# A change to a kernel

A Trainium2 kernel in raw Bass. Each change is traced through the code before it is run; then its result is given, and at the end why.

## The inputs

From the reference program:

~~~python
kernel_name = 'mk_xattn_seq_d4_seqx_r4_0947b1'
~~~

The reference program's inputs, by name, type and shape:

~~~text
x: float32 [4, 512, 256]
ctx_1024: float32 [4, 512, 256]
mask_BxSxS_ik0: int32 [4, 512, 512]
mask_BxSxS2_if1: int32 [4, 512, 512]
mask_BxSxS2_ik0: int32 [4, 512, 512]
L0_xattn_Wq1: float32 [16, 256, 16]
L0_xattn_Wk1: float32 [16, 256, 16]
L0_xattn_Wv1: float32 [16, 256, 16]
L0_xattn_Wq2: float32 [16, 256, 16]
L0_xattn_Wk2: float32 [16, 256, 16]
L0_xattn_Wv2: float32 [16, 256, 16]
L0_xattn_ln1_g: float32 [256]
L0_xattn_ln1_b: float32 [256]
L0_xattn_ln2_g: float32 [256]
L0_xattn_ln2_b: float32 [256]
L0_xattn_ln3_g: float32 [256]
L0_xattn_ln3_b: float32 [256]
L0_xattn_fc1_w: float32 [256, 256]
L0_xattn_fc1_b: float32 [256]
L0_xattn_fc2_w: float32 [256, 256]
L0_xattn_fc2_b: float32 [256]
L1_xattn_norm1_w: float32 [256]
L1_xattn_norm2_w: float32 [256]
L1_xattn_norm3_w: float32 [256]
L1_xattn_sa_wq: float32 [256, 256]
L1_xattn_sa_wk: float32 [256, 256]
L1_xattn_sa_wv: float32 [256, 256]
L1_xattn_sa_wo: float32 [256, 256]
L1_xattn_ca_wq: float32 [256, 256]
L1_xattn_ca_wk: float32 [256, 256]
L1_xattn_ca_wv: float32 [256, 256]
L1_xattn_ca_wo: float32 [256, 256]
L1_xattn_gate_w: float32 [8, 256]
L1_xattn_exp_w1: float32 [8, 1024, 256]
L1_xattn_exp_w2: float32 [8, 256, 1024]
L1_xattn_sh_w1: float32 [1024, 256]
L1_xattn_sh_w2: float32 [256, 1024]
L2_xattn_sa_wq: float32 [256, 256]
L2_xattn_sa_bq: float32 [256]
L2_xattn_sa_wk: float32 [256, 256]
L2_xattn_sa_bk: float32 [256]
L2_xattn_sa_wv: float32 [256, 256]
L2_xattn_sa_bv: float32 [256]
L2_xattn_sa_wo: float32 [256, 256]
L2_xattn_sa_bo: float32 [256]
L2_xattn_ca_wq: float32 [256, 256]
L2_xattn_ca_bq: float32 [256]
L2_xattn_ca_wk: float32 [256, 256]
L2_xattn_ca_bk: float32 [256]
L2_xattn_ca_wv: float32 [256, 256]
L2_xattn_ca_bv: float32 [256]
L2_xattn_ca_wo: float32 [256, 256]
L2_xattn_ca_bo: float32 [256]
L2_xattn_ff_w1: float32 [256, 1024]
L2_xattn_ff_b1: float32 [1024]
L2_xattn_ff_w2: float32 [1024, 256]
L2_xattn_ff_b2: float32 [256]
L2_xattn_ln1_g: float32 [256]
L2_xattn_ln1_b: float32 [256]
L2_xattn_ln2_g: float32 [256]
L2_xattn_ln2_b: float32 [256]
L2_xattn_ln3_g: float32 [256]
L2_xattn_ln3_b: float32 [256]
L3_xattn_Wq: float32 [256, 256]
L3_xattn_bq: float32 [256]
L3_xattn_Wk: float32 [256, 256]
L3_xattn_bk: float32 [256]
L3_xattn_Wv: float32 [256, 256]
L3_xattn_bv: float32 [256]
L3_xattn_gamma: float32 [256]
L3_xattn_beta: float32 [256]
~~~

## The kernel

This version passes the check below. Parts that the changes do not touch are left out, as marked.

~~~python
from contextlib import ExitStack
import concourse.bass as bass
from concourse import mybir
F32 = mybir.dt.float32
F32R = mybir.dt.float32r
BF16 = mybir.dt.bfloat16
I32 = mybir.dt.int32
U32 = mybir.dt.uint32
ALU = mybir.AluOpType
ACT = mybir.ActivationFunctionType
AX = mybir.AxisListType
B, S, D = 4, 512, 256
P = 128
KB = D // P
QT = S // P
NT = B * QT
E, HID = 8, 4 * D
HB = HID // P
SLOTS = 512
G = SLOTS // P
GS = 2 * G
BIG = float(2 ** 66)
# ... lines 23 to 26 left out
class Stage:
    def __init__(self, name, dk=16, causal=False, mask=None, length=False, kv="self", rms=False,
                 wo=False, bias=False, ln=True, eps=1e-5):
        self.name, self.dk, self.causal, self.mask, self.length = name, dk, causal, mask, length
# ... lines 31 to 35 left out
        self.halves = QT * self.couples
# ... lines 37 to 44 left out
ATT = [
    Stage("L0 self", causal=True, length=True),
    Stage("L0 cross", length=True, kv="mctx"),
    Stage("L1 self", mask=0, rms=True, wo=True, ln=False),
    Stage("L1 cross", mask=1, kv="ctx", rms=True, wo=True, ln=False),
    Stage("L2 self", mask=2, wo=True, bias=True),
    Stage("L2 cross", mask=1, kv="ctx", wo=True, bias=True),
# ... lines 52 to 56 left out
class Feed:
    def __init__(self, hb):
# ... lines 59 to 62 left out
        self.ahead = 2
FEED = {"f2": Feed(HB)}
ORDER = ["a0", "a1", "f0", "a2", "a3", "moe", "a4", "a5", "f2", "a6"]
BLOCKS = [["a0", "a1", "a2", "a3"], ["moe"], ["a4", "a5"], ["f2"], ["a6"]]
class Signal:
    def __init__(self, sem, per, unit=1, after=None):
        self.sem, self.per, self.unit, self.base = sem, per, unit, {}
        total = self.start = 1 if unit == 1 else 0
        for st in ORDER:
            self.base[st] = total
            total += (per.get(st, 0) * B + (after or {}).get(st, 0)) * unit
        self.total = total
    def at(self, st, b, k):
        b, off = b if isinstance(b, tuple) else (b, 0)
        per = self.per.get(st, 0) * self.unit
        return b * per + (self.base[st] + off * per + k * self.unit)
class Tally:
    def __init__(self, sem, unit=1):
        self.sem, self.unit, self.count, self.value = sem, unit, 0, {}
# ... lines 82 to 84 left out
    def at(self, *key):
        return self.sem, self.value.get(key, 0)
# ... lines 87 to 89 left out
def timetable(a):
    h, out = a.halves, []
# ... lines 92 to 95 left out
    for u in range(QT):
        out += [(u * h + 1, "oT", 0, u - 1), (u * h, "stack", 0, u + 3),
# ... lines 98 to 100 left out
    out += [(1, "maskld", 1, 0), (9, "maskcv", 1, 0),
            (10, "maskld", 1, 1), (14, "maskcv", 1, 1)]
# ... lines 103 to 108 left out
    out += [(9, "fx", -1, 0), (10, "fx", -1, 1), (13, "fh", -1, 0), (15, "fh", -1, 1)]
    out += [(18 + 2 * qt, "fy", -1, qt) for qt in range(QT)] + [(19 + 2 * qt, "fl", -1, qt) for qt in range(QT)]
    out += [(0, "wload", 0, 0), (1, "wscale", 0, 0), (2 * h + 3, "rawload", 0, 0)]
    return out
RAW = {"a0": "f0", "a2": "moe", "a4": "f2"}
def wanted(work, a, st, b):
    n = int(st[1:])
    return {"ot": a.wo, "y": a.wo, "ln": a.ln, "len": a.length, "qz": a.length, "pen": a.length, "maskld": a.mask is not None,
            "maskcv": a.mask is not None, "mT": a.mask is not None, "cnld": a.kv == "mctx",
            "c": a.kv == "mctx", "kvld": a.kv == "ctx", "tokens": a.rms or a.length, "norms": a.rms,
            "fx": n == 1, "fh": n == 1, "fy": n == 1, "fl": n == 1,
            "wload": b == 1 and 1 <= n < len(ATT) - 1, "wscale": b == 2 and n < len(ATT) - 1,
            "rawload": b == 2 and st in RAW}.get(work, True)
def schedule(stages, base):
    units = [(st, b) for st in stages for b in range(B)]
    end = base + len(units)
    halves = ATT[int(stages[0][1:])].halves
    couples = halves // QT
    for j in range(4 * base - 6, 4 * end + 2):
        m, u = divmod(j, 4)
        def there(g):
            return base <= g // 4 < end
        beside = {}
        for st in stages:
            for t, work, ahead, n in timetable(ATT[int(st[1:])]):
                beside.setdefault(t, []).append((st, work, ahead, n))
        for h in range(halves):
            if there(j):
                yield ("ST", j, h)
            if there(j + 2):
                yield ("S", j + 2, h)
            if there(j):
                yield ("exp", j, h)
            for of, work, ahead, n in beside.get(u * halves + h, []):
                if work in ("oT", "stack", "split", "m", "mrows"):
                    if of == stages[0] and there(4 * m + n):
                        yield (work, 4 * m + n, 0)
                    continue
                k = m + ahead
                if base <= k < end:
                    st, b = units[k - base]
                    if st == of and wanted(work, ATT[int(st[1:])], st, b):
                        yield (work, k, n)
            kb = h // couples - 1
            if h % couples == 0:
                if kb >= 0 and there(j):
                    yield ("PV", j, kb)
                if kb < 0 and there(j - 1):
                    yield ("PV", j - 1, QT - 1)
RINGED = {"x": "AD", "c": "AD", "q": "DD", "k": "DD", "V": "AA", "len": "AA", "m": "AA", "on": "DDDD",
          "ot": "AAAA", "y": "DDDD", "mT": "AAAA", "fx": "AD", "fh": "AA", "fy": "DDDD"}
def build(nc, io, ctx):
    def sb(name, shape, dt):
        return ctx.enter_context(nc.sbuf_tensor(name, shape, dt))
    def sem(name):
        return ctx.enter_context(nc.semaphore(name))
# ... lines 165 to 173 left out
    att = {f"a{n}": s for n, s in enumerate(ATT)}
    X = sb("X", [P, NT, D], F32)
# ... lines 176 to 223 left out
    c_hi = tally("c_hi")
    c_split = tally("c_split")
    c_stack = [tally(f"c_stack{n}", 16) for n in range(4)]
    c_mrows = [tally("c_mrows0", 16), tally("c_mrows1", 16)]
    c_keep = tally("c_keep")
    c_squares = tally("c_squares")
    c_sums = tally("c_sums")
    c_normed = tally("c_normed")
    c_cn = tally("c_cn", 16)
    c_cs = tally("c_cs")
# ... lines 234 to 239 stand in the diff
    c_pen = tally("c_pen")
    c_mean = tally("c_mean")
    c_root = tally("c_root")
    c_centred = tally("c_centred")
    c_done = tally("c_done")
    c_out = tally("c_out", 16)
    c_var = signal("c_var", feed=QT)
    c_rstd = signal("c_rstd", feed=QT)
    c_xh = signal("c_xh", feed=QT)
    c_xout = signal("c_xout", feed=QT)
# ... lines 250 to 299 left out
    m_sum = [sem(f"m_sum{b}") for b in range(B)]
    m_x = sem("m_x")
    spread_rows = nc.dram_tensor("moe_tokens", (NT * P, D), F32).ap()
    total = nc.dram_tensor("moe_total", ((NT + 2) * P, D), F32).ap()
    def tile(b, qt):
        return X[:, bass.ds(times(b, QT, qt), 1), :].rearrange("p o d -> p (o d)")
    x_done = {}
    def wait_x(eng, st, b):
        before = ORDER[ORDER.index(st) - 1]
        if st == "a0":
            eng.wait_ge(*((c_x0, 16) if type(b) is int and b == 0 else (c_x, 16)))
        elif before == "moe":
            eng.wait_ge(m_x, b + 1)
        elif before in FEED:
# ... lines 314 to 324 left out
    def gain(pool, st, b, qt, gamma, beta):
        pool.wait_ge(c_xh.sem, c_xh.at(st, b, qt + 1))
        pool.tensor_tensor(xh[:, qt % 2, :], xh[:, qt % 2, :], gamma, ALU.mult)
# ... lines 328 to 335 left out
    def centre(dve, st, b, qt):
# ... lines 337 to 339 left out
        dve.tensor_scalar(xh[:, r, :], y[:, r, :], mv[:, r, 0:1], rstd[:, r, :], ALU.subtract,
                          ALU.mult).then_inc(c_xh.sem, 1)
    def load_feed(sp, st):
        if st == "moe":
            sp.dma_start(raw[:, :], io["moew"][E:E + 1, :, :].rearrange("o p n -> (o p) n")).then_inc(c_raw, 16)
            return
        hb = D // P if st == "f0" else HB
        sp.dma_start(wcolf[:, 0:hb], io[f"{st}col"]).then_inc(c_rawb, 16)
        sp.dma_start(wrowf[:, :, :], io[f"{st}row"]).then_inc(c_rawb, 16)
        sp.dma_start(raw[:, 0:hb * P * 2 * KB], io[f"{st}w"]).then_inc(c_raw, 16)
    def attention_block(mem, stages):
        def sb(name, shape, dt):
            return mem.enter_context(nc.sbuf_tensor(f"{name}_{stages[0]}", shape, dt))
        base = sum(B * len(s) for s in BLOCKS[:BLOCKS.index(stages)] if s[0][0] == "a")
# ... lines 354 to 359 stand in the diff
        number = sum(s[0][0] == "a" for s in BLOCKS[:BLOCKS.index(stages)])
        xs = sb("xs", [P, QT, D], F32)
        xT = sb("xT", [P, KB, S], F32)
        kvT = sb("kvT", [P, KB, S], F32)
        parts = sb("parts", [P, KB, 4, S], F32R)
        high, low = {"q": 1, "k": 2}, {"q": 0, "k": 3}
        stacks = sb("stacks", [P, GS, 2, S], F32R)
        Q, K = stacks[:, :, 0, :], stacks[:, :, 1, :]
        narrow = sb("narrow", [64, 2, S], F32R)
        mrow, fixed = narrow[0:8, :, :], narrow[32:64, :, :].bitcast(F32)
# ... lines 370 to 372 left out
        probT = sb("probT", [P, 2, group, S], F32)
        oT = sb("oT", [P, G, S], F32)
# ... lines 375 to 377 left out
        if masked:
            ints = sb("ints", [P, QT, D], F32)
            maski = ints[:, :, :].rearrange("p q d -> p (q d)").bitcast(I32).rearrange("p (q n) -> p q n", q=2)
            maskb = sb("maskb", [P, 2, QT, S], BF16)
# ... lines 382 to 392 left out
        x2T = xs[:, :, :].rearrange("p q d -> p (q d)").rearrange("p (k n) -> p k n", k=KB)
        hT = [o[:, :, :].rearrange("p r d -> p (r d)"), oTn[:, :, :, :].rearrange("p r k n -> p (r k n)")]
        block = mem.enter_context(nc.Block())
        work = list(schedule(stages, base))
        ring, turns = {}, []
        for kind, j, n in work:
# ... lines 399 to 402 left out
            elif kind in RINGED:
                ring[kind, j, n] = len(turns)
                by = "D" if kind == "V" and att[units[j][0]].bias else RINGED[kind][n]
# ... lines 406 to 411 left out
        def fresh(j):
            m = j // 4
            return length and not att[units[m][0]].length and att[units[m - 1][0]].length
        def stack_transfers(j):
            return 9 if att[units[j // 4][0]].length or fresh(j) else 7
        for kind, j, n in work:
# ... lines 418 to 422 left out
            if kind == "oT":
# ... lines 424 to 428 left out
            if kind == "stack":
                for _ in range(stack_transfers(j)):
                    c_stack[j % 4].mark(j)
            if kind == "mrows":
                for _ in range(2):
                    c_mrows[j % 2].mark(j)
            if kind == "tokens":
                a = att[units[j][0]]
                if a.length:
                    c_keep.mark(j)
                if a.kv == "mctx":
                    c_cs.mark(j)
                if a.rms:
                    c_squares.mark(j)
            if kind == "norms":
                c_sums.mark(j)
                c_normed.mark(j)
            if kind == "cnld":
# ... lines 447 to 453 stand in the diff
            if kind == "mT" and n == QT - 1:
                for _ in range(2):
                    c_swap.mark(j)
            if kind == "qz":
                c_qz.mark(j, n)
            if kind == "pen":
                c_pen.mark(j, n)
            if kind == "ln":
                c_mean.mark(j, n)
                c_root.mark(j, n)
                c_centred.mark(j, n)
                c_done.mark(j, n)
                x_done[(*units[j], n)] = c_done.at(j, n)
                if last and n == QT - 1:
                    c_out.mark(j)
            if kind == "fl":
                c_mean.mark("f0", j, n)
                c_root.mark("f0", j, n)
                c_centred.mark("f0", j, n)
                c_done.mark("f0", j, n)
                x_done["f0", units[j][1], n] = c_done.at("f0", j, n)
            if kind == "y" and not att[units[j][0]].ln:
                x_done[(*units[j], n)] = c_rD.at("y", j, n)
        def scores_bank(j, h):
            return SB[((j - 4 * base) * halves + h) % 2]
        def halves_before(j, h, n):
            return divmod(j * halves + h - n, halves)
# ... lines 481 to 488 stand in the diff
                sp.dma_start(wcol[:, k, :], io[f"col{n}"]).then_inc(c_w[k], 16)
                sp.dma_start(wrow[:, k, :, :], io[f"row{n}"]).then_inc(c_w[k], 16)
            def same(src, count):
                return src.unsqueeze(1).to_broadcast([src.shape[0], count, src.shape[1]])
            def stack(j):
                m, u = divmod(j, 4)
                blk = u // 2
                done = c_stack[j % 4].sem
                sp.wait_ge(*c_hi.at("k", m, blk))
                sp.wait_ge(*c_rD.at("k", m, blk))
                if j >= 4 * base + 4:
                    sp.wait_ge(*c_st.at(j - 4, halves - 1))
# ... lines 501 to 507 left out
                if att[units[m][0]].length:
# ... lines 509 to 523 left out
                                 mrow[4 * t:4 * t + 4, j % 2, :].bitcast(F32)).then_inc(done, 16)
            if first:
                tokens = io["x"].rearrange("b (q p) d -> p (b q) d", p=P)
                sp.dma_start(X[:, 0:QT, :], tokens[:, 0:QT, :]).then_inc(c_x0, 16)
                sp.dma_start(identf[:, :], io["identf"]).then_inc(c_first, 16)
                weights(0)
                for dst, name in ((identb, "identb"), (causal, "causal"), (iota, "iota"), (gw, "gw"),
                                  (iota8, "iota8"), (norm3, "norm3")):
                    sp.dma_start(dst[(slice(None),) * len(dst.shape)], io[name]).then_inc(c_const, 16)
                sp.dma_start(X[:, QT:NT, :], tokens[:, QT:NT, :]).then_inc(c_x, 16)
                weights(1)
# ... lines 535 to 543 stand in the diff
                         same(fixed[0:2, 1 if length else 0, :], GS)).then_inc(c_static, 16)
            sp.wait_ge(c_static, 48 * (number + 1))
            for kind, j, n in work:
                if kind == "stack":
                    stack(j)
                if kind == "mrows":
                    minimum_rows(j)
                if kind == "kvld":
                    _, b, _, _ = stage_of(j)
                    sp.wait_ge(*c_ring.at("V", j - 1, 1))
                    sp.dma_start(kvT[:, :, :], io["ctxT"][b:b + 1, :, :, :]
                                 .rearrange("o p k n -> (o p) k n")).then_inc(c_kv.sem, 16)
                if kind == "cnld":
                    _, b, _, _ = stage_of(j)
                    sp.wait_ge(*c_ring.at("c", j - 1, 1))
# ... lines 559 to 570 stand in the diff
                        sp.wait_ge(*c_stack[3].at(4 * j - 1))
                    for r in range(2):
                        sp.dma_start(maskS[64 * r:64 * r + 64, j % 2, :, :],
                                     maskT[64 - 64 * r:128 - 64 * r, j % 2, :, :]).then_inc(c_swap.sem, 16)
                if kind == "wload":
                    st, b, _, _ = stage_of(j)
                    before = ORDER[ORDER.index(st) - 1]
                    sp.wait_ge(*x_done[f"a{int(st[1:]) - 1}", B - 1, QT - 1])
                    weights(int(st[1:]) + 1)
                if kind == "rawload":
                    st, _, _, _ = stage_of(j)
                    if st == "a0":
                        sp.wait_ge(m_cleared, 32)
                    if st == "a2":
                        sp.wait_ge(*c_rD.at("fy", base + 7, QT - 1))
                    load_feed(sp, RAW[st])
                if kind == "ln" and last and n == QT - 1:
                    _, b, _, _ = stage_of(j)
                    for t in range(QT):
                        sp.wait_ge(*c_done.at(j, t))
                    sp.dma_start(io["out"][b:b + 1, :, :].rearrange("o (q p) d -> p (o q) d", p=P),
                                 X[:, b * QT:(b + 1) * QT, :]).then_inc(c_out.sem, 16)
# ... lines 593 to 595 left out
        def _(pool):
            def scale(n):
                a, k = ATT[n], n % 2
                wait_weights(pool, n)
                wq = wt[:, k, :, WQ:WK]
                pool.tensor_scalar(wq, wq, -a.dk ** -0.5, None, ALU.mult)
                pool.tensor_scalar(wcol[:, k, 0:KB], wcol[:, k, 0:KB], -a.dk ** -0.5, None, ALU.mult)
# ... lines 603 to 621 left out
            def first_query(j, blk):
# ... lines 623 to 627 left out
                pool.tensor_tensor(qz[:, blk, :, :], parts[:, blk, 1::-1, 0:1].bitcast(F32).to_broadcast([P, 2, 32]),
                                   selz[:, :].unsqueeze(1).to_broadcast([P, 2, 32]), ALU.mult).then_inc(c_qz.sem, 1)
            def lengths(j, blk):
# ... lines 631 to 633 left out
                pool.tensor_scalar(energy[:, blk, :], energy[:, blk, :], 0.0, -1.0, ALU.is_equal, ALU.mult)
# ... lines 635 to 646 left out
                pool.tensor_scalar(lens[:, blk, 2:3], lens[:, blk, 1:2], 0.0, BIG, ALU.mult, ALU.add)
                pool.drain()
                if j > base:
                    before = 4 * (j - 1) + 2 * blk + 1
                    pool.wait_ge(*c_stack[before % 4].at(before))
                pool.tensor_scalar(pen[:, blk, :], iota[0:8, :], lens[:, blk, 0:1], lens[:, blk, 2:3], ALU.is_ge, ALU.mult)\
                    .then_inc(c_pen.sem, 1)
            for kind, j, n in work:
# ... lines 655 to 658 left out
                if kind == "wscale":
                    st, _, _, _ = stage_of(j)
                    scale(int(st[1:]) + 1)
                if kind == "tokens":
                    st, b, a, _ = stage_of(j)
                    tiles = X[:, b * QT:(b + 1) * QT, :]
                    if a.rms:
# ... lines 666 to 668 left out
                        pool.tensor_tensor(xs[:, :, :], tiles, tiles, ALU.mult).then_inc(c_squares.sem, 1)
                    if a.kv == "mctx":
                        pool.wait_ge(*c_keep.at(j))
                        pool.wait_ge(*c_cn.at(j))
                        pool.tensor_tensor(cn[:, :, :], cn[:, :, :], keep[:, 1, b * QT:(b + 1) * QT].unsqueeze(2)
                                           .to_broadcast([P, QT, D]), ALU.mult).then_inc(c_cs.sem, 1)
                if kind == "norms":
                    st, b, a, _ = stage_of(j)
                    pool.wait_ge(*c_sums.at(j))
                    pool.tensor_tensor(rs4[:, :], ms[:, :], minus_half[:, :], ALU.pow)
                    pool.drain()
                    pool.tensor_tensor(xs[:, :, :], X[:, b * QT:(b + 1) * QT, :],
# ... lines 681 to 689 stand in the diff
                    r = n % 2
                    key = (j, n) if kind == "ln" else ("f0", j, n)
                    gamma, beta = (wrow[:, k, 2, :], wrow[:, k, 3, :]) if kind == "ln" else (wrowf[:, 1, :], wrowf[:, 2, :])
                    if kind == "fl" and j == base + 4 and n == 0:
                        pool.wait_ge(c_rawb, 32)
                    pool.wait_ge(*c_mean.at(*key))
                    pool.tensor_tensor(ve[:, r, :], mv[:, r, 1:2], eps_of[a.eps], ALU.add)
                    pool.drain()
                    pool.tensor_tensor(rstd[:, r, :], ve[:, r, :], minus_half[:, 0:1], ALU.pow)\
                        .then_inc(c_root.sem, 1)
                    pool.wait_ge(*c_centred.at(*key))
                    pool.tensor_tensor(xh[:, r, :], xh[:, r, :], gamma, ALU.mult)
# ... lines 702 to 704 left out
        def _(pe):
# ... lines 706 to 710 left out
            def key_scores(j, h):
                m, u = divmod(j, 4)
                _, _, a, _ = stage_of(m)
# ... lines 714 to 718 left out
                for e in range(2):
                    rows, g = a.place(u, 2 * p + e)
                    last = pe.matmul(scores_bank(j, h)[:, e, q0:S], K[rows, g, kb * P:(kb + 1) * P],
                                     Q[rows, g, q0:S], start=True, stop=not (a.causal or a.mask is not None))
                if not (a.causal or a.mask is not None):
                    last.then_inc(c_st.sem, 1)
            def key_penalties(j, h):
                m, u = divmod(j, 4)
                _, _, a, _ = stage_of(m)
                kb, _ = divmod(h, couples)
                q0 = a.since(kb)
                if a.mask is not None and u == 0 and h == 0:
                    pe.wait_ge(*c_rA.at("mT", m, QT - 1))
                    pe.wait_ge(*c_swap.at(m))
                for e in range(2):
# ... lines 734 to 736 left out
                    if a.mask is not None:
# ... lines 738 to 741 left out
                if a.causal or a.mask is not None:
                    last.then_inc(c_st.sem, 1)
            def query_scores(j, n):
                m, u = divmod(j, 4)
                _, _, a, _ = stage_of(m)
# ... lines 747 to 763 left out
            def outputs(j, kb):
                m, u = divmod(j, 4)
                _, _, a, _ = stage_of(m)
# ... lines 767 to 773 left out
                for x in range(group):
                    c = (u * group + x) * slot
                    last = pe.matmul(OB[x * slot:(x + 1) * slot, q0:S], V[:, m % 2, kb, c:c + slot],
                                     probT[:, kb % 2, x, q0:S], start=(kb == 0), stop=(kb == QT - 1))
# ... lines 778 to 782 left out
            for kind, j, n in work:
# ... lines 784 to 791 left out
                if kind not in RINGED:
                    continue
                bank_free(kind, j, n)
                out = bank(kind, j, n)
                if kind == "m":
# ... lines 797 to 801 left out
                    continue
                st, b, a, k = stage_of(j)
                if kind == "x":
# ... lines 805 to 809 left out
                    for qt in range(QT):
                        src = xs[:, qt, :] if a.rms else X[:, b * QT + qt, :]
# ... lines 812 to 839 left out
                if kind == "mT":
                    if n == 0:
                        pe.wait_ge(*c_maskb.at(j, 1))
                    for qt in range(QT):
                        last = pe.matmul(out[:, qt * P:(qt + 1) * P], maskb[:, j % 2, qt, n * P:(n + 1) * P],
# ... lines 845 to 852 left out
                if kind == "fx":
                    if n == 0:
                        pe.wait_ge(*c_done.at(j, QT - 1))
                    for qt in range(QT):
                        last = pe.transpose(out[:, qt * P:(qt + 1) * P], X[:, b * QT + qt, n * P:(n + 1) * P],
# ... lines 858 to 872 left out
                if kind == "on":
                    pe.wait_ge(*c_oT.at(4 * j + 3))
                    for g in range(G):
                        last = pe.transpose(out[:, g * P:(g + 1) * P], oT[:, g, n * P:(n + 1) * P], identf[:, :])
# ... lines 877 to 886 left out
                last.then_inc(c_ring.sem, 1)
        @block.scalar
        def _(act):
            if first:
                for s in (c_thigh, c_whigh, c_high):
                    act.sem_inc(s.sem, s.start)
            for kind, j, n in work:
                if kind == "exp":
                    m, u = divmod(j, 4)
                    _, _, a, _ = stage_of(m)
# ... lines 897 to 902 stand in the diff
                                   bias=0.0, scale=-1.0).then_inc(c_exp.sem, 1)
# ... lines 904 to 909 stand in the diff
                if kind == "m":
                    act.wait_ge(*c_ring.at("m", j, 0))
                    act.wait_ge(*c_mrows[j % 2].at(j - 2))
                    act.activation(mrow[:, j % 2, :], bank("m", j, 0)[0:8, :], ACT.Copy).then_inc(c_rA.sem, 1)
                if kind == "len":
                    act.wait_ge(*c_ring.at("len", j, n))
                    act.wait_ge(*c_pen.at(j - 1, n))
                    act.activation(energy[:, n, :], bank("len", j, n)[0:8, :], ACT.Copy).then_inc(c_rA.sem, 1)
                if kind == "fx" and n == 0:
                    act.wait_ge(*c_ring.at("fx", j, 0))
# ... lines 920 to 926 left out
                if kind not in ("x", "c", "q", "k", "V", "mT", "ot"):
                    continue
                st, b, a, k = stage_of(j)
# ... lines 930 to 940 left out
                if kind in ("q", "k"):
# ... lines 942 to 945 left out
                    if j > base:
# ... lines 947 to 950 left out
                if kind == "V" and not a.bias:
                    if j == base and n == 0:
# ... lines 953 to 967 left out
        def _(dve):
            def moments_of(n):
                r = n % 2
                dve.drain()
                dve.bn_stats(bn[:, r, :], y[:, r, :])
                dve.drain()
                dve.bn_aggr(mv[:, r, :], bn[:, r, :]).then_inc(c_mean.sem, 1)
            if first:
                for s in (c_var, c_xh, c_tlow, c_wlow, c_low, c_hD):
                    dve.sem_inc(s.sem, s.start)
                dve.memset(selz[:, :], 0.0)
                dve.drain()
# ... lines 980 to 985 stand in the diff
                    m, u = divmod(j, 4)
                    _, _, a, _ = stage_of(m)
                    qt, p = divmod(n, couples)
                    w = a.width(qt)
                    if a.mask is not None and u == 0 and n == 0:
                        dve.wait_ge(*c_maskb.at(m, 1))
                    for e in range(2):
                        out = negm[:, j % 3, qt, 2 * p + e:2 * p + e + 1]
                        sc = bank("S", j, n, e)[:, 0:w]
                        dve.wait_ge(*c_ring.at("S", j, n, e))
                        if a.mask is None:
                            least = dve.tensor_reduce(out, sc, AX.X, ALU.min)
                        else:
                            least = dve.tensor_tensor_reduce(sc, sc, maskb[:, m % 2, qt, :], 1.0, BIG * 2, ALU.add,
                                                             ALU.min, out)
                        least.then_inc(c_rD.sem, 1)
                if kind == "split":
# ... lines 1003 to 1005 left out
                    dve.tensor_scalar(mx[:, j % 2, :, 0:8:apart], negm[:, j % 3, :, :], -1.0, None, ALU.mult)
                    dve.drain()
                    dve.scalar_tensor_tensor(out=mx[:, j % 2, :, 1:8:apart], in0=negm[:, j % 3, :, :], scalar=-1.0,
                                             in1=mx[:, j % 2, :, 0:8:apart].bitcast(F32), op0=ALU.mult,
                                             op1=ALU.subtract).then_inc(c_split.sem, 1)
                if kind not in ("tokens", "norms", "x", "c", "q", "k", "V", "on", "y", "ln", "fx", "fy", "fl"):
                    continue
                st, b, a, k = stage_of(j)
                which = int(st[1:])
                if kind == "tokens" and a.length:
                    wait_x(dve, st, b)
                    dve.tensor_reduce(amax[:, which, :], X[:, b * QT:(b + 1) * QT, :], AX.X, ALU.max,
# ... lines 1018 to 1020 left out
                                      ALU.is_gt).then_inc(c_keep.sem, 1)
                if kind == "norms":
                    dve.wait_ge(*c_squares.at(j))
                    dve.tensor_reduce(ss[:, :], xs[:, :, :], AX.X, ALU.add)
                    dve.drain()
                    dve.tensor_scalar(ms[:, :], ss[:, :], 1.0 / D, 1e-5, ALU.mult, ALU.add).then_inc(c_sums.sem, 1)
                if kind == "x" and n == 1:
                    dve.wait_ge(*c_ring.at("x", j, 1))
                    if a.rms:
                        dve.wait_ge(c_ready, which + 1)
                        dve.tensor_scalar(xT[:, 1, :], bank("x", j, 1)[:, :], wcol[:, k, 5:6], None,
# ... lines 1032 to 1037 stand in the diff
                if kind in ("q", "k"):
                    col = n + (KB if kind == "k" else 0)
                    if n == 0 and kind == "q":
                        dve.wait_ge(c_ready, which + 1)
                    dve.wait_ge(*c_hi.at(kind, j, n))
                    dve.scalar_tensor_tensor(
                        out=parts[:, n, low[kind], :], in0=bank(kind, j, n)[:, :],
                        scalar=wcol[:, k, col:col + 1], in1=parts[:, n, high[kind], :].bitcast(F32),
                        op0=ALU.add, op1=ALU.subtract).then_inc(c_rD.sem, 1)
                if kind == "V" and a.bias:
                    if j == base and n == 0:
# ... lines 1049 to 1055 left out
                if kind == "on":
# ... lines 1057 to 1064 left out
                    if a.length:
                        dve.scalar_tensor_tensor(out=given, in0=view[:, :, 0:a.dk],
                                                 scalar=keep[:, which, b * QT + n:b * QT + n + 1], in1=share,
                                                 op0=ALU.mult, op1=ALU.mult).then_inc(c_rD.sem, 1)
                    else:
                        dve.tensor_tensor(given, view[:, :, 0:a.dk], share, ALU.mult).then_inc(c_rD.sem, 1)
# ... lines 1071 to 1087 left out
                if kind == "fy":
# ... lines 1089 to 1094 left out
                    dve.scalar_tensor_tensor(out=y[:, n % 2, :], in0=junk[:, :],
                                             scalar=keep[:, 0, b * QT + n:b * QT + n + 1], in1=tile(b, n),
                                             op0=ALU.mult, op1=ALU.add)
                    moments_of(n)
                if kind in ("ln", "fl"):
# ... lines 1100 to 1103 left out
                    dve.tensor_scalar(xh[:, r, :], y[:, r, :], mv[:, r, 0:1], rstd[:, r, :], ALU.subtract,
                                      ALU.mult).then_inc(c_centred.sem, 1)
    def feed_block(mem, stages):
        st = stages[0]
        f = FEED[st]
        def sb(name, shape, dt):
            return mem.enter_context(nc.sbuf_tensor(f"{name}_{st}", shape, dt))
        tokens = sb("tokens", [P, 2, KB, B * S], F32R)
# ... lines 1112 to 1125 left out
        def _(pool):
# ... lines 1127 to 1133 left out
        def _(pe):
            for b in range(B):
                for kb in range(KB):
                    j = b * KB + kb
                    if j == 0:
                        wait_x(pe, st, B - 1)
                    if j >= 4:
                        pe.wait_ge(c_tlow.sem, c_tlow.at(st, 0, j - 3))
                    for qt in range(QT):
                        last = pe.transpose(RING[j % 4][:, qt * P:(qt + 1) * P],
                                            X[:, b * QT + qt, kb * P:(kb + 1) * P], identf[:, :])
                    last.then_inc(c_turned.sem, 1)
            pe.wait_ge(c_tlow.sem, c_tlow.at(st, 0, QT * KB))
            for m in range(f.blocks + f.ahead):
# ... lines 1148 to 1159 left out
                i = m - f.ahead
# ... lines 1161 to 1173 left out
        def _(act):
            act.wait_ge(c_rawb, 64)
            wait_x(act, st, B - 1)
# ... lines 1177 to 1192 left out
        def _(dve):
            def add(unit):
                for t in range(QT):
# ... lines 1196 to 1199 left out
                    dve.tensor_tensor(y[:, t % 2, :], junk[:, :], X[:, n, :], ALU.add)
# ... lines 1201 to 1206 left out
            wait_x(dve, st, B - 1)
            for j in range(QT * KB):
                b, kb = j // KB, j % KB
                dve.wait_ge(c_thigh.sem, c_thigh.at(st, 0, j + 1))
                dve.scalar_tensor_tensor(
                    out=tokens[:, 1, kb, b * S:(b + 1) * S], in0=RING[j % 4],
                    scalar=1.0, in1=tokens[:, 0, kb, b * S:(b + 1) * S].bitcast(F32),
                    op0=ALU.mult, op1=ALU.subtract).then_inc(c_tlow.sem, 1)
# ... lines 1215 to 1219 left out
            for m in range(f.blocks):
# ... lines 1221 to 1223 left out
                i = m - f.ahead + 1
# ... lines 1225 to 1227 left out
    def routed_block(mem):
# ... lines 1229 to 1235 left out
        tokens = sb("tokens", [P, 2, KB, B * S], F32R)
# ... lines 1237 to 1250 left out
        expert_i = sb("expert_i", [P, TILES], I32)
# ... lines 1252 to 1255 left out
        lanes, count_i = y[:, 1, 0:P], y[:, 1, P:2 * P].bitcast(I32)
# ... lines 1257 to 1263 left out
        placei = free[:, 128:128 + 6 * NT].bitcast(I32).rearrange("p (k t) -> p k t", k=3)
# ... lines 1265 to 1271 left out
        def xs(b):
            return area[:, b * QT * D:(b + 1) * QT * D].rearrange("p (q d) -> p q d", q=QT)
# ... lines 1274 to 1297 left out
        TURN = RING[3]
        rank = TURN[:, 0:P].rearrange("p (n e) -> p n e", e=E)
        sums = TURN[:, P:2 * P].rearrange("p (n e) -> p n e", e=E)
        inverse = TURN[:, 2 * P:2 * P + 2 * HALVES]
        RANK_AT, INVERSE_AT, ROWS_AT = 6, 15, 1
        @block.sync
        def _(sp):
            for b in range(B):
                sp.wait_ge(m_xs, b + 1)
                sp.dma_start(spread_rows[b * QT * P:(b + 1) * QT * P, :].rearrange("(q p) d -> p q d", p=P), xs(b))\
                    .then_inc(m_store, 16)
            sp.wait_ge(m_tiles, 1)
            for i in range(TILES):
                e = sp.value_load(expert_i[0:1, i:i + 1], min_val=0, max_val=E)
                for c in range(4):
                    sp.wait_ge(m_wlow, 4 * i + c + 1)
# ... lines 1314 to 1322 stand in the diff
                pool.wait_ge(m_mean, b + 1)
                pool.tensor_tensor(rs4[:, :], ms[:, :], minus_half[:, :], ALU.pow)
                pool.drain()
                pool.tensor_tensor(xs(b), X[:, b * QT:(b + 1) * QT, :],
                                   rs4[:, :].unsqueeze(2).to_broadcast([P, QT, D]), ALU.mult).then_inc(m_xs, 1)
            pool.memset(ones, 1.0)
            pool.iota(count_i, pattern=[[1, P]], base=0, channel_multiplier=0)
            pool.drain()
            pool.tensor_copy(lanes, count_i)
            pool.drain()
            pool.iota(count_i[:, 0:NT], pattern=[[P, NT]], base=1, channel_multiplier=1)
            pool.iota(count_i[:, NT:NT + 2], pattern=[[P, 2]], base=NT * P + 1, channel_multiplier=1)
# ... lines 1335 to 1345 left out
            def scatter(i):
# ... lines 1347 to 1351 left out
                for j in range(2):
                    pool.indirect_dma_start(
                        out=total[:, :], in_=scaled(i, j), in_offset=None, compute_op=ALU.add,
# ... lines 1355 to 1368 left out
        def _(pe):
            def logits(b):
# ... lines 1371 to 1379 left out
                if b == B - 1:
# ... lines 1381 to 1448 left out
            def ranks():
# ... lines 1450 to 1453 left out
                pe.matmul(sums, ones, member[:, 2, :, :], start=True, stop=True).then_inc(m_rank, 1)
            def inverses(k):
                pe.wait_ge(m_onehot, k + 1)
                _, _, lane, pair = onehot(k)
# ... lines 1458 to 1461 left out
            for b in range(B):
                for kb in range(KB):
# ... lines 1464 to 1468 left out
                    for qt in range(QT):
                        last = pe.transpose(RING[j % 4][:, qt * P:(qt + 1) * P], xs(b)[:, qt, kb * P:(kb + 1) * P],
# ... lines 1471 to 1474 left out
            logits(B - 1)
# ... lines 1476 to 1489 left out
        def _(act):
# ... lines 1491 to 1507 left out
            wait_x(act, "moe", B - 1)
            for j in range(QT * KB):
                b, kb = j // KB, j % KB
                if kb == 0:
                    for n in (0, 1) if b == 0 else (b + 1,) if b + 1 < QT else ():
                        act.activation(xs(n), X[:, n * QT:(n + 1) * QT, :], ACT.Square).then_inc(m_square, 1)
# ... lines 1514 to 1539 left out
        def _(dve):
# ... lines 1541 to 1545 left out
            def mean_square(b):
                dve.drain()
                dve.wait_ge(m_square, b + 1)
                dve.tensor_reduce(ss[:, :], xs(b), AX.X, ALU.add)
# ... lines 1550 to 1552 left out
                dve.tensor_scalar(ms[:, :], ss[:, :], 1.0 / D, 1e-5, ALU.mult, ALU.add).then_inc(m_mean, 1)
            def add(unit):
                for t in range(QT):
                    n = unit * QT + t
                    dve.wait_ge(m_unit, n + 1)
                    dve.tensor_tensor(X[:, n, :], unit_out(t), X[:, n, :], ALU.add).then_inc(m_added, 1)
# ... lines 1559 to 1572 left out
            def members():
# ... lines 1574 to 1576 left out
                for c in range(2):
                    dve.tensor_tensor(member[:, c, :, :], iota8[:, :].unsqueeze(1).to_broadcast([P, NT, E]),
                                      chosen[:, c, :].unsqueeze(2).to_broadcast([P, NT, E]), ALU.is_equal)
# ... lines 1580 to 1582 left out
            def gates():
# ... lines 1584 to 1588 left out
                dve.tensor_tensor(gate[:, 1, :], gap[:, 1, :], gate[:, 0, :], ALU.mult)
            def extents():
                dve.wait_ge(m_rank, 1)
                dve.tensor_reduce(many[:, :], sums.rearrange("p n e -> p e n"), AX.X, ALU.add)
                dve.tensor_scalar(spans[:, 2, :], iota8[:, :], float(SL), None, ALU.mult)
# ... lines 1594 to 1597 left out
                dve.tensor_reduce(spans[:, 0, :], grid[:, 0:E, :], AX.X, ALU.add)
                dve.drain()
                dve.tensor_tensor(grid[:, 0:E, :], upto[:, :, :], spans[:, 0, :].unsqueeze(1).to_broadcast([P, E, E]),
                                  ALU.mult)
                dve.drain()
                dve.tensor_reduce(spans[:, 1, :], grid[:, 0:E, :], AX.X, ALU.add)
            def experts():
# ... lines 1605 to 1609 left out
                dve.tensor_reduce(expert_f[:, :], grid[:, :, :], AX.X, ALU.add)
                dve.tensor_scalar(spans[:, 2, :], spans[:, 2, :], float(SL), None, ALU.mult)
                dve.drain()
                dve.tensor_copy(expert_i[:, :], expert_f[:, :]).then_inc(m_tiles, 1)
            def places():
                dve.tensor_tensor(lg[:, :, :], rank, spans[:, 2, :].unsqueeze(1).to_broadcast([P, NT, E]), ALU.add)
                dve.drain()
                for c in range(2):
                    dve.tensor_tensor(member[:, c, :, :], member[:, c, :, :], lg[:, :, :], ALU.mult)
                dve.drain()
                for c in range(2):
                    dve.tensor_reduce(place[:, c, :], member[:, c, :, :], AX.X, ALU.add)
# ... lines 1622 to 1629 left out
            def onehots(k):
                c, n = divmod(k * QT, NT)
                number, weight, lane, _ = onehot(k)
# ... lines 1633 to 1638 left out
                dve.tensor_tensor(weight, lanes[:, 0:HALVES].unsqueeze(1).to_broadcast([P, QT, HALVES]),
                                  high.to_broadcast([P, QT, HALVES]), ALU.is_equal)
                dve.tensor_tensor(lane, lanes.unsqueeze(1).to_broadcast([P, QT, P]),
                                  low.to_broadcast([P, QT, P]), ALU.is_equal)
                dve.drain()
                dve.tensor_tensor(number, weight, token_no[:, n:n + QT].unsqueeze(2).to_broadcast([P, QT, HALVES]),
                                  ALU.mult)
                dve.drain()
                dve.tensor_tensor(weight, weight, gate[:, c, n:n + QT].unsqueeze(2).to_broadcast([P, QT, HALVES]),
                                  ALU.mult).then_inc(m_onehot, 1)
            def addresses():
# ... lines 1650 to 1652 left out
                for j in range(2):
                    dve.tensor_scalar(lost[:, 0, j:HALVES:2], inverse[:, j:HALVES:2], 0.0, spare[:, j:j + 1],
                                      ALU.is_equal, ALU.mult)
# ... lines 1656 to 1685 left out
            wait_x(dve, "moe", B - 1)
            mean_square(0)
            for j in range(QT * KB):
                b, kb = j // KB, j % KB
                if kb == 0 and b + 1 < B:
                    mean_square(b + 1)
                dve.wait_ge(m_thigh, j + 1)
                dve.scalar_tensor_tensor(
                    out=tokens[:, 1, kb, b * S:(b + 1) * S], in0=RING[j % 4], scalar=norm3[:, kb:kb + 1],
                    in1=tokens[:, 0, kb, b * S:(b + 1) * S].bitcast(F32), op0=ALU.mult, op1=ALU.subtract)\
# ... lines 1696 to 1700 left out
            for s in range(STEPS):
# ... lines 1702 to 1705 left out
                if 0 <= nxt < TILES:
                    wlow(nxt, at)
                    if at == ROWS_AT:
                        dve.wait_ge(m_rowhigh, (nxt + 1) * KB)
                        for kb in range(KB):
                            dve.scalar_tensor_tensor(
                                out=rowsT[:, nxt % 2, 1, kb, :], in0=TURN[:, kb * SL:(kb + 1) * SL],
                                scalar=norm3[:, kb:kb + 1], in1=rowsT[:, nxt % 2, 0, kb, :].bitcast(F32),
                                op0=ALU.mult, op1=ALU.subtract).then_inc(m_rowlow, 1)
                if s < SHARED:
                    route(s)
# ... lines 1717 to 1726 stand in the diff
                feed_block(mem, stages)
            elif stages[0] == "moe":
                routed_block(mem)
            else:
                attention_block(mem, stages)
def kernel(**inputs):
    import ml_dtypes
    import numpy as np
    import concourse.bacc as bacc
    from concourse.bass_utils import run_bass_kernel_spmd
# ... lines 1737 to 1759 left out
    arrays = {"x": v["x"], "ctx": v["ctx_1024"],
              "ctxT": v["ctx_1024"].transpose(0, 2, 1).reshape(B, KB, P, S).transpose(0, 2, 1, 3),
              "mask0": v["mask_BxSxS_ik0"], "mask1": v["mask_BxSxS2_if1"], "mask2": v["mask_BxSxS2_ik0"]}
    for n, (wq, wk, wv, wo, bq, bk, bv, bo, g, be, nw) in enumerate(ws):
# ... lines 1764 to 1766 left out
    for st, w1, b1, w2, b2, g, be in (
            ("f0", v[L0 + "fc1_w"].T, v[L0 + "fc1_b"], v[L0 + "fc2_w"].T, v[L0 + "fc2_b"],
             v[L0 + "ln3_g"], v[L0 + "ln3_b"]),
            ("f2", v[L2 + "ff_w1"], v[L2 + "ff_b1"], v[L2 + "ff_w2"], v[L2 + "ff_b2"],
             v[L2 + "ln3_g"], v[L2 + "ln3_b"])):
# ... lines 1772 to 1781 left out
    arrays["causal"] = np.where(p[None, :] > p[:, None], BIG, 0.0).astype(bf16)
# ... lines 1783 to 1789 left out
        which = column // dk % 4
# ... lines 1791 to 1793 left out
    io = {name: nc.dram_tensor(f"in_{name}", a.shape, mybir.dt.from_np(a.dtype), kind="ExternalInput").ap()
          for name, a in arrays.items()}
    io["out"] = nc.dram_tensor("out", (B, S, D), F32, kind="ExternalOutput").ap()
    with ExitStack() as ctx:
        build(nc, io, ctx)
    r = run_bass_kernel_spmd(nc, [{f"in_{name}": a for name, a in arrays.items()}], core_ids=[0])
    return r.results[0]["out"]
~~~

## The check

Each version is built for the chip and then run in the instruction-level simulator with its race detector on. The run must end, and the outputs must be finite and agree with the reference within bounds. A version can fail by a data race, a semaphore race, a deadlock, NaN or inf, wrong values, a read of memory that it has not written, or a refusal by the build. The simulator fills memory that was never written with NaN and refuses most reads of bytes that still belong to an earlier tile.

## Change 1, to the kernel above

~~~diff
--- before.py
+++ after.py
@@ -234,6 +234,7 @@
     c_kv = tally("c_kv", 16)
     c_mask = tally("c_mask", 16)
     c_maskb = tally("c_maskb")
+    c_early = sem("c_early")
     c_swap = tally("c_swap", 16)
     c_selz = sem("c_selz")
     c_qz = tally("c_qz")
@@ -354,6 +355,7 @@
         units = {base + n: unit for n, unit in enumerate((st, b) for st in stages for b in range(B))}
         a0 = att[stages[0]]
         heads, slot, group, couples, halves = a0.heads, a0.slot, a0.per_group, a0.couples, a0.halves
+        routed = stages[0] == "a4"
         first, last = stages[0] == ORDER[0], stages[-1] == ORDER[-1]
         length = any(att[st].length for st in stages)
         masked = any(att[st].mask is not None for st in stages)
@@ -447,7 +449,7 @@
                 c_cn.mark(j)
             if kind == "kvld":
                 c_kv.mark(j)
-            if kind == "maskld":
+            if kind == "maskld" and not (routed and j == base and n == 1):
                 c_mask.mark(j, n)
             if kind == "maskcv":
                 c_maskb.mark(j, n)
@@ -481,8 +483,22 @@
         def stage_of(m):
             st, b = units[m]
             return st, b, att[st], int(st[1:]) % 2
+        def sums(b):
+            return probT[:, :, :, :].rearrange("p a g n -> p (a g n)")[:, b * QT * D:(b + 1) * QT * D]\
+                .rearrange("p (q d) -> p q d", q=QT)
+        early = oT[:, :, :].rearrange("p g n -> p (g n)")[:, 0:2 * S].bitcast(I32).rearrange("p (q n) -> p q n", q=2)
+        def mask_half(j, n):
+            return early if routed and j == base and n == 1 else maski
         @block.sync
         def _(sp):
+            def mask_load(j, n):
+                _, b, a, _ = stage_of(j)
+                sp.dma_start(mask_half(j, n)[:, :, :], io[f"mask{a.mask}"][b:b + 1, n * 2 * P:(n + 1) * 2 * P, :]
+                             .rearrange("o (q p) n -> p (o q) n", p=P))\
+                    .then_inc(c_early if routed and j == base and n == 1 else c_mask.sem, 16)
+            def sum_load(b):
+                sp.dma_start(sums(b), total[b * QT * P:(b + 1) * QT * P, :].rearrange("(q p) d -> p q d", p=P))\
+                    .then_inc(m_sum[b], 16)
             def weights(n):
                 k = n % 2
                 sp.dma_start(wt[:, k, :, :], io[f"w{n}"]).then_inc(c_w[k], 16)
@@ -535,9 +551,16 @@
                 sp.wait_ge(m_zero, 1)
                 sp.dma_start(total[0:NT * P, :].rearrange("(p n) d -> p (n d)", p=P), raw[:, :]).then_inc(m_cleared, 16)
                 sp.dma_start(total[NT * P:(NT + 2) * P, :].rearrange("(p n) d -> p (n d)", p=P), raw[:, 0:2 * D])                    .then_inc(m_cleared, 16)
+            if routed:
+                sum_load(0)
+                for n in range(2):
+                    mask_load(base, n)
             sp.wait_ge(c_fixed, number + 1)
             sp.dma_start(stacks[ROW_HIGH:P:4, :, :, :].rearrange("p g a n -> p (g a) n").bitcast(F32),
                          same(fixed[0:32, 0, :], 2 * GS)).then_inc(c_static, 16)
+            if routed:
+                for b in range(1, B):
+                    sum_load(b)
             sp.wait_ge(c_static, 48 * number + 16)
             sp.dma_start(stacks[ROW_HIGH:P:32, :, 1, :].bitcast(F32), same(fixed[0:4, 1, :], GS)).then_inc(c_static, 16)
             sp.dma_start(stacks[ROW_PEN:P:64, :, 0, :].bitcast(F32),
@@ -559,12 +582,12 @@
                     sp.dma_start(cn[:, :, :], io["ctx"][b:b + 1, :, :]
                                  .rearrange("o (q p) d -> p (o q) d", p=P)).then_inc(c_cn.sem, 16)
                 if kind == "maskld":
-                    _, b, a, _ = stage_of(j)
+                    if routed and j == base:
+                        continue
                     sp.wait_ge(*c_maskb.at(*((j, 0) if n else (j - 1, 1))))
                     if n == 0 and fresh(4 * j):
                         sp.wait_ge(*c_ring.at("c", j - 1, 1))
-                    sp.dma_start(maski[:, :, :], io[f"mask{a.mask}"][b:b + 1, n * 2 * P:(n + 1) * 2 * P, :]
-                                 .rearrange("o (q p) n -> p (o q) n", p=P)).then_inc(c_mask.sem, 16)
+                    mask_load(j, n)
                 if kind == "mT" and n == QT - 1:
                     sp.wait_ge(*c_rA.at("mT", j, n))
                     if fresh(4 * j):
@@ -681,9 +704,12 @@
                                        rs4[:, :].unsqueeze(2).to_broadcast([P, QT, D]), ALU.mult)\
                         .then_inc(c_normed.sem, 1)
                 if kind == "maskcv":
-                    pool.wait_ge(*c_mask.at(j, n))
+                    if routed and j == base and n == 1:
+                        pool.wait_ge(c_early, 16)
+                    else:
+                        pool.wait_ge(*c_mask.at(j, n))
                     pool.wait_ge(*c_rD.at("S", 4 * (j - 2) + 3, halves - 1, 1))
-                    pool.tensor_scalar(maskb[:, j % 2, 2 * n:2 * n + 2, :], maski[:, :, :], 0.0, BIG, ALU.is_equal, ALU.mult)\
+                    pool.tensor_scalar(maskb[:, j % 2, 2 * n:2 * n + 2, :], mask_half(j, n)[:, :, :], 0.0, BIG, ALU.is_equal, ALU.mult)\
                         .then_inc(c_maskb.sem, 1)
                 if kind in ("ln", "fl"):
                     st, b, a, k = stage_of(j)
@@ -897,6 +923,8 @@
                     kb, p = divmod(n, couples)
                     q0 = a.since(kb)
                     act.wait_ge(*c_st.at(j, n))
+                    if routed and j == 4 * base and n == 0:
+                        act.wait_ge(m_x, B)
                     if p == 0:
                         act.wait_ge(*c_pv.at(*divmod(4 * j + kb - 2, 4)))
                     act.activation(probT[:, kb % 2, 2 * p:2 * p + 2, q0:S], scores_bank(j, n)[:, :, q0:S], ACT.Exp,
@@ -904,6 +932,8 @@
                 if kind == "oT":
                     m, u = divmod(j, 4)
                     act.wait_ge(*c_pv.at(j, QT - 1))
+                    if routed and j == 4 * base:
+                        act.wait_ge(*c_maskb.at(base, 1))
                     if u == 0:
                         act.wait_ge(*c_ring.at("on", m - 1, QT - 1))
                     act.activation(oT[:, u, :], OB[:, :], ACT.Copy).then_inc(c_oT.sem, 1)
@@ -980,6 +1010,12 @@
                 dve.wait_ge(c_first, 16)
                 dve.tensor_reduce(selz[:, 0:8], identf[:, :].rearrange("p (n d) -> p n d", d=16), AX.X, ALU.add)\
                     .then_inc(c_selz, 1)
+            def add_sums(b):
+                dve.wait_ge(m_sum[b], 16)
+                dve.tensor_tensor(X[:, b * QT:(b + 1) * QT, :], X[:, b * QT:(b + 1) * QT, :], sums(b), ALU.add)\
+                    .then_inc(m_x, 1)
+            if routed:
+                add_sums(0)
             dve.memset(mx[:, :, :, :].bitcast(F32), 0.0)
             for kind, j, n in work:
                 if kind == "S":
@@ -1032,6 +1068,9 @@
                                           ALU.mult).then_inc(c_rD.sem, 1)
                     else:
                         dve.tensor_copy(xT[:, 1, :], bank("x", j, 1)[:, :]).then_inc(c_rD.sem, 1)
+                    if routed and j == base:
+                        for n in range(1, B):
+                            add_sums(n)
                 if kind == "c" and n == 1:
                     dve.wait_ge(*c_ring.at("c", j, 1))
                     dve.tensor_copy(kvT[:, 1, :], bank("c", j, 1)[:, :]).then_inc(c_rD.sem, 1)
@@ -1314,9 +1353,6 @@
                     sp.dma_start(raw[:, quarter(c)], io["moew"][bass.ds(e, 1), :, quarter(c)]
                                  .rearrange("o p n -> (o p) n")).then_inc(m_raw[c], 16)
             sp.wait_ge(m_scatter, 32 * TILES)
-            for b in range(B):
-                sp.dma_start(xs(b), total[b * QT * P:(b + 1) * QT * P, :].rearrange("(q p) d -> p q d", p=P))\
-                    .then_inc(m_sum[b], 16)
         @block.gpsimd
         def _(pool):
             for b in range(B):
@@ -1717,10 +1753,6 @@
                 u = s - 2 - HB + 1
                 if u >= 0 and u % HB == 0 and u // HB < QT:
                     add(u // HB)
-            for b in range(B):
-                dve.wait_ge(m_sum[b], 16)
-                dve.tensor_tensor(X[:, b * QT:(b + 1) * QT, :], X[:, b * QT:(b + 1) * QT, :], xs(b), ALU.add)\
-                    .then_inc(m_x, 1)
     for stages in BLOCKS:
         with ExitStack() as mem:
             if stages[0] in FEED:
~~~

### Trace

1. The hunks in order.
   - New semaphore `c_early`.
   - Flag `routed = stages[0] == "a4"`.
   - `c_mask.mark` skipped for (base, 1) when routed.
   - Helpers `sums(b)` (view of `probT`), `early` (I32 view of `oT`), `mask_half`, `mask_load`, `sum_load`.
   - Sync prologue: `sum_load(0)` and two mask loads before the `c_fixed` wait, then `sum_load(1..3)` after one static DMA.
   - `maskld` at `base` skipped when routed, and the load moved into `mask_load`.
   - Pool `maskcv` waits on `c_early` for (base, 1) and reads `mask_half`.
   - ACT: the first exp waits `m_x` for B, and the first `oT` waits `c_maskb.at(base, 1)`.
   - DVE: `add_sums(0)` first, `add_sums(1..3)` after `x` n = 1 of `base`.
   - The routed block loses its four `total` loads and four adds into `X`.

2. Sizes of the views. `B * QT * D` = 4·4·256 = 4096 floats. `probT` is `[P, 2, group, S]`. In `outputs`, `OB[x * slot:(x + 1) * slot]` over `group` heads and `c = (u * group + x) * slot` for u of 0..3 must span SLOTS = 512 columns, so group·slot = 128. With 16 heads of dk 16 in 512 slots, slot = 32 and group = 4. That makes 2·4·512 = 4096, and `sums(3)` covers 3072..4095, exactly the end. `early` is the first 1024 of `oT`'s 4·512 = 2048 floats, bitcast and shaped `[P, 2, 512]`, the same as `maski`. All indices are inside, and no SBUF is added.

3. Are the `total` loads ordered behind the scatters? The routed block's sync stream still ends with `sp.wait_ge(m_scatter, 32 * TILES)`. The same queue issues `sum_load` later, in the next `nc.Block`. The Trainium skill (DMA page) asks for the completion semaphore of the earlier DMA before a dependent one is issued, and that wait does it on the issuing engine. Closed.

4. Could the prologue DMAs overwrite memory the routed block still uses? `sum_load(0)` does not stand behind `c_fixed`. Block a4's unchanged `dve.memset(mx...)` had no wait in front of it in that block, and it likewise writes newly allocated bytes that PE, ACT or a DMA may have held in the routed block. That is sound if, as is likely, the end of a `Block` joins the engines. The sync stream reaches that end only after all scatters, so their `scaled` sources have been read. The routed block's `m_raw` weight loads and `spread_rows` stores feed work that the scatters depend on. What `Block` does at its exit is not printed, so this rests on that inference.

5. `X` in `add_sums`. Each unit's tiles were written by `add(unit)` on DVE in the routed block. The new read of `X[:, 0:QT, :]` follows the block boundary and a wait on `m_sum[0]`. Units 1 to 3 come later still. The DVE page warns that same-engine read-after-write needs a semaphore or an intervening operation. Here the block's end and the wait stand between. The four adds touch disjoint tiles, so none reads another's result. Each `m_sum[b]` receives one DMA of 16 and is waited at 16.

6. Who reads `X` early? PE transposes `X[:, b * QT + qt, :]` for `x`; `wait_x` with `before == "moe"` waits `m_x` ≥ b + 1. For b = 0 that is 1, given by `add_sums(0)` at the head of DVE. For b = 1 it is 2, from the adds after `x` of `base`. The exact call in 805-809 is left out, but the printed `wait_x` is the helper for it and its threshold matches the new order. `m_x` is raised only by DVE, in order, so no count can be met by another increment. DVE's own later `y` reads of `X` come after PE banks of that unit, whose chain began with the `m_x` wait.

7. `probT` hand-over. Writers: DMA (`m_sum`), then ACT exp. Reader: DVE adds. ACT waits `m_x` ≥ 4 at `j == 4 * base and n == 0`. `there(j)` is false below 4·base, so (4·base, 0) is the first exp of the block. Later exps follow it on ACT's strict FIFO. At `m_x` = 4 every add has finished, and each add had waited for its own load. Closed.

8. Can step 7 deadlock? `sum_load(1..3)` needs `c_fixed` from pool's setup, which the unit loop does not gate. DVE reaches them once `x` n = 1 of `base` has run, which needs PE's transposes and `m_x` ≥ 1. `x` of `base` must precede its q, k, stack and scores, and the work range starts at 4·base − 6, before any exp. Nothing up to there waits for an exp of this block. PE may stall on `m_x` ≥ 2 at `x` of base + 1, but by then it has already signalled `x` (base, 1), the one DVE waits for. No cycle.

9. Does the new inner loop over `n` on DVE break later tests? After it n = 3, while kind is still "x". The following `if`s test kind "c", "q"/"k", "V" and others, and kind "x" enters none of the printed ones. The outer `for` then rebinds n. `sums` as a name is a function only inside `attention_block`; the PSUM view `sums` belongs to `routed_block`.

10. Mask half 0 of `base`. It lands in `maski` with one DMA on `c_mask.sem`, matching the remaining `mark(base, 0)`. Half 1 lands in `early` and raises `c_early` to 16, the only increment. The tally therefore gives (base + 1, 0) the next multiple of 16, and the sync stream issues exactly that DMA next because `maskld` at `base` hits `continue`. The two loads in flight use separate semaphores. Before (base + 1, 0) overwrites `maski`, sync waits `c_maskb.at(base, 1)`, a count that includes the (base, 0) conversion. Closed.

11. The omitted `fresh` wait in the prologue concerned `cn` traffic. Neither a4 nor a5 is `mctx`, and neither has `length`, so `fresh` is false here. The dropped `c_maskb.at(base - 1, 1)` wait guarded a buffer of an earlier block. The mask number is right too: unit `base` is a4, b = 0, `mask2`, rows 0..255 and 256..511.

12. `early` against `oT`. It covers `oT[:, 0]` and `oT[:, 1]`. ACT's first write is `oT` for j = 4·base, which now waits `c_maskb.at(base, 1)`; the u = 1 write is behind it on the same FIFO. Pool's conversion waits `c_early` and an S count of base − 2, an earlier block. `maskcv` for `base` is scheduled with ahead 1, before unit `base`, and DVE's first S already needs the same count, so no new cycle. PE reads `oT` only after all four `oT` writes. Operand types match the old conversion, and pool reads SBUF only.

13. Lines 603-621 and 375-377 are left out, so an initial fill of `probT` or `oT` cannot be excluded from print. Exp writes the rows and columns PV reads for a non-causal stage, and `oT` is written over its full 128 partitions, so none is needed.

14. Weighing: every removed wait has a counterpart, counts agree, and no cycle appears. The riskiest new access is the DMA into `probT` shared with the first exp, closed by `act.wait_ge(m_x, B)`. Next is `early` inside `oT`, closed by the wait on `c_maskb.at(base, 1)`. The residual risk is in the left-out setup lines and the block boundary. The forecast is that the version passes.

Verdict before the run: it passes the check (chance of passing: 88 in 100).

### Result

The version passed the check. It also gave the right result on a Trainium2 chip.

## Why change 1 passed

A near version failed with a semaphore race:

~~~text
SemaphoreRace: Pool (I-23261) waits for semaphore $132 c_mask >= 272, which can be met by SP (I-22758) (incremented it to 272) and also by SP (I-22759) (incremented it to 288): on hardware the wait may pass after either.
~~~

From that version to this one (the hunks that bear on the fault; 4 others are left out):

~~~diff
--- before.py
+++ after.py
@@ -243,4 +235,5 @@
     c_mask = tally("c_mask", 16)
     c_maskb = tally("c_maskb")
+    c_early = sem("c_early")
     c_swap = tally("c_swap", 16)
     c_selz = sem("c_selz")
@@ -456,5 +450,5 @@
             if kind == "kvld":
                 c_kv.mark(j)
-            if kind == "maskld":
+            if kind == "maskld" and not (routed and j == base and n == 1):
                 c_mask.mark(j, n)
             if kind == "maskcv":
@@ -502,5 +495,6 @@
                 _, b, a, _ = stage_of(j)
                 sp.dma_start(mask_half(j, n)[:, :, :], io[f"mask{a.mask}"][b:b + 1, n * 2 * P:(n + 1) * 2 * P, :]
-                             .rearrange("o (q p) n -> p (o q) n", p=P)).then_inc(c_mask.sem, 16)
+                             .rearrange("o (q p) n -> p (o q) n", p=P))\
+                    .then_inc(c_early if routed and j == base and n == 1 else c_mask.sem, 16)
             def sum_load(b):
                 sp.dma_start(sums(b), total[b * QT * P:(b + 1) * QT * P, :].rearrange("(q p) d -> p q d", p=P))\
@@ -711,5 +705,8 @@
                         .then_inc(c_normed.sem, 1)
                 if kind == "maskcv":
-                    pool.wait_ge(*c_mask.at(j, n))
+                    if routed and j == base and n == 1:
+                        pool.wait_ge(c_early, 16)
+                    else:
+                        pool.wait_ge(*c_mask.at(j, n))
                     pool.wait_ge(*c_rD.at("S", 4 * (j - 2) + 3, halves - 1, 1))
                     pool.tensor_scalar(maskb[:, j % 2, 2 * n:2 * n + 2, :], mask_half(j, n)[:, :, :], 0.0, BIG, ALU.is_equal, ALU.mult)\
~~~

The easiest place to break was the pair of mask loads that `for n in range(2): mask_load(base, n)` issues back to back. Before the change, sync waited `c_maskb.at(j, 0)` before the second load, so only one was in flight.

In the near version both loads incremented `c_mask`. Units of a2 and a3 had made 8·2 = 16 loads, or 256, so half 0 of `base` is counted as 272 and half 1 as 288. The message names exactly those two SP increments against Pool's wait for 272. The Trainium skill's DMA page states the rule: two DMAs in flight on one semaphore can satisfy a wait before the first has landed. Pool could then convert a partly loaded `maski`.

The passing version sends half 1 to `c_early`, skips its `c_mask.mark`, and has Pool wait `c_early` for 16. Half 0 keeps 272 alone. The next `c_mask` load, (base + 1, 0), counts to 288 and is issued only after sync waits `c_maskb.at(base, 1)`.

The trace in hindsight. Step 10 decided it: separate semaphores for the two loads, with the tally adjusted. Step 14 is false in "every removed wait has a counterpart": the prologue loads drop `c_maskb.at(base - 1, 1)` and `c_maskb.at(base, 0)` with no replacing wait; the first guarded an earlier block's buffer, as step 11 says, and the second became needless through `early` and `c_early`. Step 4 rests on an inference about `Block` exit, step 13 on left-out setup lines, step 2 partly on left-out `Stage` fields. The simulator run found no race, deadlock or unwritten read in them, and the chip run gave the right result.

To carry over. When a change hoists two DMA loads so that both are in flight, check that each has its own semaphore, or that every wait reached while both are in flight counts both, and that the counts expected by later waits leave out any load moved to another semaphore.
